# Conditioned low-rank mixture layer, then shared and top-6 routed experts

A Trainium2 kernel in raw Bass, and a series of changes to it. Each change is traced through the code, then its result is given.

The kernel runs 2048 tokens in four groups of 512. The tensor, scalar and vector engines mix the inputs, apply a mixture of eight low-rank maps, multiply each batch by condition weights streamed through the eight slots of `cw_s`, and choose six of 64 experts per token. Pool scatters token ids and weights into `table`; Pool gathers each expert's up to 384 tokens into `xg`, the engines, after a shared-expert pass, run the expert, and Pool accumulates three blocks of rows into `acc[0]` to `acc[2]` by indirect DMA. The sums are then loaded over `cT_all` and `cw_s`, added to `base` and stored. Every order between engines is a semaphore count: loads and stores add 16, compute instructions add 1, and `link` counts dependent vector instructions on `s_v`.

## The inputs

The reference program's inputs, by name, type and shape:

~~~text
x: float32 [64, 32, 256]
itok_B_0_7: int32 [64]
fside_8xS_0: float32 [8, 32]
itok_B_0_15: int32 [64]
L0_cond_weights: float32 [8, 32, 32]
L0_ffn_U: float32 [8, 256, 64]
L0_ffn_V: float32 [8, 64, 256]
L0_ffn_W1: float32 [256, 256]
L0_ffn_b1: float32 [256]
L0_ffn_W2: float32 [256, 8]
L0_ffn_b2: float32 [8]
L1_cond_W: float32 [16, 256, 256]
L1_cond_b: float32 [16, 256]
L1_ffn_gate_w: float32 [64, 256]
L1_ffn_w_gate: float32 [64, 176, 256]
L1_ffn_w_up: float32 [64, 176, 256]
L1_ffn_w_down: float32 [64, 256, 176]
L1_ffn_sh_gate: float32 [352, 256]
L1_ffn_sh_up: float32 [352, 256]
L1_ffn_sh_down: float32 [256, 352]
~~~

## The kernel

This version passes the check below.

~~~python
from contextlib import ExitStack
import concourse.bass as bass
from concourse import mybir
F32 = mybir.dt.float32
BF16 = mybir.dt.bfloat16
I32 = mybir.dt.int32
U32 = mybir.dt.uint32
ALU = mybir.AluOpType
ACT = mybir.ActivationFunctionType
AX = mybir.AxisListType
P = 128
B, S, D = 64, 32, 256
N = B * S
NS0, NS1 = 8, 16
K0, R0 = 8, 64
E, TOPK, F, FS = 64, 6, 176, 352
CAP = 2 * ((N * TOPK + E - 1) // E)
DC = D // P
G = 4
GT = N // G
TG = GT // P
TT = N // P
BG = B // G
BT = P // S
KR = K0 * R0
KC = KR // P
TJ = CAP // P
LROWS = P * E * TJ
FR, FT = P, F - P
CU = 64
WROW = DC * (FR + CU + FT + FR) + D
SCH = [(0, P), (P, P), (2 * P, FS - 2 * P)]
NW = 8
UE = 4
assert TJ * P == CAP and G * GT == N and BG % NW == 0
def program(nc, x, xT, idq0, idb0, idb1, w0, fs0, W1, b1, W2, b2, VT, UT, cW, cb, gT, wblk, wdt, sgu, sd, out):
    ctx = ExitStack()
    with ctx:
        def sb(name, shape, dt=F32):
            return ctx.enter_context(nc.sbuf_tensor(name, shape, dt))
        def sem(name):
            return ctx.enter_context(nc.semaphore(name))
        rows = nc.dram_tensor("token_rows", [N + P, D], F32).ap()
        table = nc.dram_tensor("slot_table", [LROWS, 2], I32).ap()
        acc = [nc.dram_tensor(f"acc{j}", [N + P, D], F32).ap() for j in range(TJ)]
        ident = sb("ident", [P, P])
        identb = sb("identb", [P, P], BF16)
        tri = sb("tri", [P, P], BF16)
        onesb = sb("onesb", [P, P], BF16)
        ones8 = sb("ones8", [NS0, P])
        sel = sb("sel", [3 * K0, KR], BF16)
        iota64 = sb("iota64", [P, E])
        e_off = sb("e_off", [P, E])
        pcol = sb("pcol", [P, 1])
        iota_i = sb("iota_i", [P, E], I32)
        e_off_i = sb("e_off_i", [P, E], I32)
        pcol_i = sb("pcol_i", [P, 1], I32)
        tokid = sb("tokid", [P, TT], I32)
        zrow = sb("zrow", [P, D])
        linit = sb("linit", [P, E * TJ, 2], I32)
        i_q0 = sb("i_q0", [P, TT], I32)
        f_q0 = sb("f_q0", [P, TT])
        i_b0 = sb("i_b0", [NS0, B], I32)
        i_b1 = sb("i_b1", [NS1, B], I32)
        f_b0 = sb("f_b0", [NS0, B])
        f_b1 = sb("f_b1", [NS1, B])
        oh1 = sb("oh1", [NS1, B])
        wall = sb("wall", [P, NS0, S])
        maskq = sb("maskq", [P, NS0, TT], U32)
        gath0 = sb("gath0", [P, TT, S])
        bd = sb("bd", [P, TT, P])
        fs_s = sb("fs_s", [NS0, S])
        bias0 = sb("bias0", [NS0, B, S])
        W1s = sb("W1s", [P, DC, D])
        b1s = sb("b1s", [P, DC])
        W2s = sb("W2s", [P, DC, K0])
        b2s = sb("b2s", [P, K0])
        VTs = sb("VTs", [P, DC, KR])
        UTs = sb("UTs", [P, KC, D])
        cbs = sb("cbs", [NS1, D])
        cbT = sb("cbT", [P, DC, B])
        gTs = sb("gTs", [P, DC, E])
        sgus = sb("sgus", [P, DC, 2, FS])
        sds = sb("sds", [P, len(SCH), D])
        base = sb("base", [P, TT, D])
        cT_all = sb("cT_all", [P, DC, N])
        x_g = sb("x_g", [P, TG, D])
        xT_g = sb("xT_g", [P, DC, GT])
        h0T = sb("h0T", [P, DC, GT])
        hT = sb("hT", [P, DC, GT])
        lg = sb("lg", [P, TG, K0])
        lgm = sb("lgm", [P, TG])
        alp = sb("alp", [P, TG, K0])
        alr = sb("alr", [P, TG, K0])
        als = sb("als", [P, TG, K0, 3], BF16)
        alT = sb("alT", [3 * K0, GT], BF16)
        spread = sb("spread", [P, 2, GT])
        z = sb("z", [P, KC, GT])
        x1T = sb("x1T", [P, DC, GT])
        cw_s = sb("cw_s", [P, NW, DC, D])
        cT = sb("cT", [P, DC, GT])
        ctok = sb("ctok", [P, TG, D])
        Ls = sb("Ls", [P, TG, E])
        Lm = sb("Lm", [P, TG, E])
        v8 = sb("v8", [P, TG, 8])
        i8 = sb("i8", [P, TG, 8], U32)
        i8f = sb("i8f", [P, TG, 8])
        v8m = sb("v8m", [P, TG, 8])
        zs = sb("zs", [P, TG])
        s6 = sb("s6", [P, TG])
        OH = sb("OH", [P, TOPK, TG * E])
        M = sb("M", [P, TG * E], BF16)
        mc = sb("mc", [P, TG + 1, E], BF16)
        sa = sb("sa", [P, TG * E])
        sbb = sb("sbb", [P, TG * E])
        sc = sb("sc", [P, TG * E])
        slf = sb("slf", [P, TOPK, TG])
        sli = sb("sli", [P, TOPK, TG], I32)
        pair = sb("pair", [P, TG, TOPK, 2], I32)
        sil = sb("sil", [P, len(SCH), GT])
        hs = sb("hs", [P, len(SCH), GT])
        lst = sb("lst", [P, E * TJ, 2], I32)
        wb = sb("wb", [P, 2, WROW])
        wt = sb("wt", [FT, 2, D])
        ids = sb("ids", [P, UE, TJ], I32)
        wcol = sb("wcol", [P, UE, TJ])
        xg = sb("xg", [P, 2, TJ, D])
        xgT = sb("xgT", [P, 2, DC, CAP])
        sg = sb("sg", [P, 2, CAP])
        hh = sb("hh", [P, 2, 2, CAP])
        yo = sb("yo", [P, 2, TJ, D])
        yin = [t[:, 0:TJ * TG * D].rearrange("p (j t d) -> p j t d", j=TJ, d=D)
               for t in (cT_all[:, :, :].rearrange("p k n -> p (k n)"), cw_s[:, :, :, :].rearrange("p s k n -> p (s k n)"))]
        bank = [ctx.enter_context(nc.psum_tensor(f"bank{i}", [P, 512], F32)) for i in range(8)]
        bankb = bank[1][:, :].bitcast(BF16)
        def gcol(b, k, lo, n):
            o = k * (FR + CU + FT + FR) + lo
            return wb[:, b, o:o + n]
        def g_first(b, k): return gcol(b, k, 0, FR)
        def rest(b, k): return gcol(b, k, FR, CU + FT)
        def u_first(b, k): return gcol(b, k, FR + CU + FT, FR)
        def down_first(b): return wb[:, b, WROW - D:WROW]
        s_tick = sem("tick")
        s_const = sem("consts_made")
        s_dve0 = sem("dve_setup")
        s_ids = sem("ids_loaded")
        s_wall = sem("mix_weights_loaded")
        s_w = sem("layer_weights_loaded")
        s_ws = sem("shared_weights_loaded")
        s_init = sem("scratch_initialised")
        s_cbp = sem("cond_bias_in_psum")
        s_cbT = sem("cond_bias_ready")
        s_x = sem("x_loaded")
        s_xT = sem("xT_loaded")
        s_pf = sem("pairs_free")
        s_mix = sem("mixed_in_psum")
        s_h0 = sem("h0_ready")
        s_hp = sem("hidden_in_psum")
        s_h = sem("hidden_ready")
        s_vx = sem("vx_in_psum")
        s_lp = sem("mixture_logits_in_psum")
        s_lr = sem("mixture_logits_read")
        s_e = sem("mixture_exp_in")
        s_eo = sem("mixture_exp_out")
        s_al = sem("alpha_split")
        s_aTp = sem("alphaT_in_psum")
        s_aT = sem("alphaT_ready")
        s_sp = sem("spread_in_psum")
        s_spr = sem("spread_ready")
        s_z = sem("z_ready")
        s_up = sem("u_in_psum")
        s_x1 = sem("x1_ready")
        s_x1p = sem("x1_rows_in_psum")
        s_base = sem("base_ready")
        s_cw = [sem(f"cond_weights_loaded{i}") for i in range(NW)]
        s_cwf = sem("cond_weights_used")
        s_c = sem("cond_ready")
        s_call = sem("cond_kept")
        s_cv = sem("sums_chain")
        s_ctp = sem("cond_rows_in_psum")
        s_ct = sem("cond_rows_ready")
        s_rows = sem("cond_rows_stored")
        s_rp = sem("router_logits_in_psum")
        s_rr = sem("router_logits_read")
        s_m8 = sem("router_shifted")
        s_m8e = sem("router_exp_out")
        s_M = sem("choice_mask_ready")
        s_rk = sem("rank_in_psum")
        s_rkr = sem("rank_read")
        s_pair = sem("pairs_ready")
        s_scat = sem("pairs_scattered")
        s_v = sem("vector_chain")
        s_sh = sem("shared_in_psum")
        s_sil = sem("shared_silu_ready")
        s_hs = sem("shared_hidden_ready")
        s_sdp = sem("shared_down_in_psum")
        s_sb = sem("shared_added")
        s_lst = sem("slot_table_loaded")
        s_wb = [sem(f"expert_weights_loaded{i}") for i in range(2)]
        s_ids2 = sem("slot_ids_copied")
        s_xg = [sem(f"tokens_gathered{i}") for i in range(2)]
        s_xp = sem("tokensT_in_psum")
        s_xs = sem("tokensT_ready_scalar")
        s_xv = sem("tokensT_ready_vector")
        s_gu = sem("gate_up_in_psum")
        s_sg = sem("silu_ready")
        s_hh = sem("expert_hidden_ready")
        s_dp = sem("down_in_psum")
        s_ys = sem("rows_ready_scalar")
        s_yv = sem("rows_ready_vector")
        s_acc = [sem(f"rows_added{j}") for j in range(TJ)]
        s_yin = [sem(f"sums_loaded{j}") for j in range(2)]
        s_fin = sem("output_ready")
        s_out = sem("output_stored")
        block = ctx.enter_context(nc.Block())
        ACC0 = 16
        PV = 28
        @block.sync
        def _(sp):
            sp.dma_start(i_q0[:, :], idq0).then_inc(s_ids, 16)
            sp.dma_start(i_b0[:, :], idb0).then_inc(s_ids, 16)
            sp.dma_start(i_b1[:, :], idb1).then_inc(s_ids, 16)
            for q in range(BT):
                sp.dma_start(wall[q * S:(q + 1) * S, :, :], w0.rearrange("n c d -> c n d")).then_inc(s_wall, 16)
            sp.dma_start(fs_s[:, :], fs0).then_inc(s_wall, 16)
            sp.dma_start(x_g[:, :, :], x[0:GT, :].rearrange("(t p) d -> p t d", p=P)).then_inc(s_x, 16)
            sp.dma_start(W1s[:, :, :], W1.rearrange("(k p) n -> p k n", p=P)).then_inc(s_w, 16)
            sp.dma_start(b1s[:, :], b1).then_inc(s_w, 16)
            sp.dma_start(W2s[:, :, :], W2.rearrange("(k p) n -> p k n", p=P)).then_inc(s_w, 16)
            sp.dma_start(b2s[:, :], b2.rearrange("(a n) -> a n", a=1).to_broadcast([P, K0])).then_inc(s_w, 16)
            sp.dma_start(VTs[:, :, :], VT.rearrange("(k p) n -> p k n", p=P)).then_inc(s_w, 16)
            sp.dma_start(xT_g[:, :, :], xT[:, 0:GT].rearrange("(k p) n -> p k n", p=P)).then_inc(s_xT, 16)
            sp.dma_start(UTs[:, :, :], UT.rearrange("(k p) n -> p k n", p=P)).then_inc(s_w, 16)
            sp.dma_start(cbs[:, :], cb).then_inc(s_w, 16)
            sp.dma_start(gTs[:, :, :], gT.rearrange("(k p) n -> p k n", p=P)).then_inc(s_w, 16)
            def cond_weights(n, slot):
                which = sp.value_load(i_b1[0:1, bass.ds(n, 1)], min_val=0, max_val=NS1 - 1)
                sp.dma_start(cw_s[:, slot, :, :], cW[bass.ds(which, 1), :, :].rearrange("a (k p) n -> p (a k) n", p=P))\
                  .then_inc(s_cw[slot], 16)
            sp.wait_ge(s_ids, 48)
            for n in range(NW):
                cond_weights(n, n)
            sp.dma_start(sgus[:, :, :, :], sgu.rearrange("(k p) a n -> p k a n", p=P)).then_inc(s_ws, 16)
            for c, (lo, n) in enumerate(SCH):
                sp.dma_start(sds[0:n, c, :], sd[lo:lo + n, :]).then_inc(s_ws, 16)
            sp.wait_ge(s_const, 4)
            sp.dma_start(table.rearrange("(p n) c -> p (n c)", p=P), linit[:, :, :].rearrange("p n c -> p (n c)")).then_inc(s_init, 16)
            sp.dma_start(rows[N:N + P, :], zrow[:, :]).then_inc(s_init, 16)
            def group(g, last):
                if not last:
                    sp.wait_ge(s_mix, 2 * g + 2)
                    sp.sem_inc(s_tick, 1)
                    sp.dma_start(x_g[:, :, :], x[bass.ds((g + 1) * GT, GT), :].rearrange("(t p) d -> p t d", p=P)).then_inc(s_x, 16)
                    sp.wait_ge(s_x1, 2 * g + 2)
                    sp.sem_inc(s_tick, 1)
                    sp.dma_start(xT_g[:, :, :], xT[:, bass.ds((g + 1) * GT, GT)].rearrange("(k p) n -> p k n", p=P)).then_inc(s_xT, 16)
                for m in range(BG - NW if last else BG):
                    sp.wait_ge(s_cwf, g * BG + m + 1)
                    sp.sem_inc(s_tick, 1)
                    cond_weights(g * BG + m + NW, m % NW)
                sp.wait_ge(s_ct, 2 * g + 2)
                sp.sem_inc(s_tick, 1)
                sp.dma_start(rows[bass.ds(g * GT, GT), :].rearrange("(t p) d -> p t d", p=P), ctok[:, :, :]).then_inc(s_rows, 16)
            with sp.Fori(0, G - 1) as g:
                group(g, False)
            group(G - 1, True)
            def weights(e, b):
                sp.dma_start(wb[:, b, :], wblk[bass.ds(e, 1), :, :].rearrange("a p n -> p (a n)")).then_inc(s_wb[b], 16)
                sp.dma_start(wt[:, b, :], wdt[bass.ds(e, 1), :, :].rearrange("a p n -> p (a n)")).then_inc(s_wb[b], 16)
            weights(0, 0)
            weights(1, 1)
            sp.wait_ge(s_scat, 16 * TOPK * TT)
            sp.dma_start(lst[:, :, :].rearrange("p n c -> p (n c)"), table.rearrange("(p n) c -> p (n c)", p=P)).then_inc(s_lst, 16)
            with sp.Fori(0, E // 2 - 1) as i:
                for b in range(2):
                    sp.wait_ge(s_dp, TJ * (2 * i + b + 1))
                    sp.sem_inc(s_tick, 1)
                    weights(2 * i + b + 2, b)
            for q in range(G):
                for j in range(TJ):
                    if q == 0:
                        sp.wait_ge(s_acc[j], ACC0 + 16 * E)
                if q >= 2:
                    sp.wait_ge(s_fin, q - 1)
                for j in range(TJ):
                    sp.dma_start(yin[q % 2][:, j, :, :], acc[j][q * GT:(q + 1) * GT, :].rearrange("(t p) d -> p t d", p=P)).then_inc(s_yin[q % 2], 16)
                if q >= 1:
                    sp.wait_ge(s_fin, q)
                    sp.dma_start(out[(q - 1) * GT:q * GT, :].rearrange("(t p) d -> p t d", p=P), base[:, (q - 1) * TG:q * TG, :]).then_inc(s_out, 16)
            sp.wait_ge(s_fin, G)
            sp.dma_start(out[(G - 1) * GT:G * GT, :].rearrange("(t p) d -> p t d", p=P), base[:, (G - 1) * TG:G * TG, :]).then_inc(s_out, 16)
            sp.wait_ge(s_out, 16 * G)
        @block.gpsimd
        def _(pool):
            pool.sem_inc(s_pf, 1)
            pool.memset(zrow[:, :], 0.0)
            pool.memset(linit[:, :, :], 0)
            pool.memset(ident[:, :], 0.0)
            pool.memset(tri[:, :], 1.0)
            pool.memset(sel[:, :], 1.0)
            pool.memset(onesb[:, :], 1.0)
            pool.memset(ones8[:, :], 1.0)
            pool.iota(e_off_i[:, :], [[TJ, E]], base=0, channel_multiplier=0)
            pool.iota(iota_i[:, :], [[1, E]], base=0, channel_multiplier=0)
            pool.iota(pcol_i[:, :], [[0, 1]], base=0, channel_multiplier=1)
            pool.iota(tokid[:, :], [[P, TT]], base=0, channel_multiplier=1).then_inc(s_const, 1)
            pool.wait_ge(s_const, 1)
            pool.affine_select(out=ident[:, :], in_=ident[:, :], compare_op=ALU.not_equal, fill=1.0, base=0,
                               pattern=[[-1, P]], channel_multiplier=1)
            pool.affine_select(out=tri[:, :], in_=tri[:, :], compare_op=ALU.is_gt, fill=0.0, base=0,
                               pattern=[[1, P]], channel_multiplier=-1).then_inc(s_const, 1)
            selv = sel[:, :].rearrange("p (k r) -> p k r", r=R0)
            pool.affine_select(out=selv, in_=selv, compare_op=ALU.is_ge, fill=0.0, base=0,
                               pattern=[[-3, K0], [0, R0]], channel_multiplier=1)
            pool.iota(linit[:, :, 0], [[0, E * TJ]], base=N, channel_multiplier=1).then_inc(s_const, 1)
            pool.wait_ge(s_const, 3)
            pool.affine_select(out=selv, in_=selv, compare_op=ALU.is_ge, fill=0.0, base=2,
                               pattern=[[3, K0], [0, R0]], channel_multiplier=-1)
            pool.tensor_copy(identb[:, :], ident[:, :]).then_inc(s_const, 1)
            for j in range(TJ):
                pool.dma_start(acc[j].rearrange("(p r) d -> p r d", p=P),
                               zrow[:, :].unsqueeze(1).to_broadcast([P, (N + P) // P, D])).then_inc(s_acc[j], 16)
            pool.wait_ge(s_init, 32)
            with pool.Fori(0, G) as g:
                pool.wait_ge(s_pair, g + 1)
                pool.sem_inc(s_tick, 1)
                for t in range(TG):
                    for k in range(TOPK):
                        pool.indirect_dma_start(table, bass.IndirectOffsetOnAxis(sli[:, k, t:t + 1], 0),
                                                pair[:, t, k, :], None, bounds_check=LROWS - 1, oob_is_err=False)\
                            .then_inc(s_scat, 16)
                pool.wait_ge(s_scat, (g + 1) * 16 * TOPK * TG)
                pool.sem_inc(s_pf, 1)
            def gathers(e, u):
                b = u % 2
                pool.tensor_copy(ids[:, u % UE, :], lst[:, bass.ds(e * TJ, TJ), 0]).then_inc(s_ids2, 1)
                pool.tensor_copy(wcol[:, u % UE, :], lst[:, bass.ds(e * TJ, TJ), 1].bitcast(F32)).then_inc(s_ids2, 1)
                pool.wait_ge(s_ids2, 2 * e + 2)
                pool.sem_inc(s_tick, 1)
                for j in range(TJ):
                    pool.indirect_dma_start(xg[:, b, j, :], None, rows, bass.IndirectOffsetOnAxis(ids[:, u % UE, j:j + 1], 0))\
                        .then_inc(s_xg[b], 16)
            def scatters(e, u):
                for j in range(TJ):
                    if j == 0:
                        pool.wait_ge(s_ys, e + 2)
                        pool.sem_inc(s_tick, 1)
                    else:
                        pool.wait_ge(s_yv, 2 * e + j + 2)
                    pool.wait_ge(s_acc[j], ACC0 + 16 * e)
                    pool.sem_inc(s_tick, 1)
                    pool.indirect_dma_start(acc[j], bass.IndirectOffsetOnAxis(ids[:, u % UE, j:j + 1], 0),
                                            yo[:, u % 2, j, :], None, compute_op=ALU.add).then_inc(s_acc[j], 16)
            pool.wait_ge(s_lst, 16)
            pool.wait_ge(s_rows, 16 * G)
            gathers(0, 0)
            def experts(e0, last):
                for u in range(UE):
                    e = e0 + u
                    if not (last and u == UE - 1):
                        pool.wait_ge(s_xp, 2 * e + 2)
                        pool.sem_inc(s_tick, 1)
                        gathers(e + 1, u + 1)
                    scatters(e, u)
            with pool.Fori(0, E // UE - 1) as i:
                experts(i * UE, False)
            experts(E - UE, True)
        @block.scalar
        def _(act):
            act.sem_inc(s_ys, 1)
            act.wait_ge(s_cbp, 1)
            act.activation(cbT[:, :, :].rearrange("p k b -> p (k b)"), bank[7][:, 0:DC * B], ACT.Copy).then_inc(s_cbT, 1)
            with act.Fori(0, G) as g:
                act.wait_ge(s_mix, 2 * g + 1)
                act.activation(h0T[:, 0, :], bank[0][:, :], ACT.Copy).then_inc(s_h0, 1)
                for c in range(DC):
                    act.wait_ge(s_hp, 2 * g + 1 + c)
                    act.activation(hT[:, c, :], bank[2 + c][:, :], ACT.Relu, bias=b1s[:, c:c + 1]).then_inc(s_h, 1)
                act.wait_ge(s_e, g + 1)
                act.activation(alp[:, :, :], lg[:, :, :], ACT.Exp).then_inc(s_eo, 1)
                act.wait_ge(s_aTp, g + 1)
                act.activation(alT[:, :], bankb[0:3 * K0, 0:GT], ACT.Copy).then_inc(s_aT, 1)
                for c in range(KC):
                    act.wait_ge(s_sp, KC * g + c + 1)
                    if c >= 2:
                        act.wait_ge(s_z, KC * g + c - 1)
                    act.activation(spread[:, c % 2, :], bank[2 + c % 2][:, :], ACT.Copy).then_inc(s_spr, 1)
                for h in range(2):
                    act.wait_ge(s_x1p, 2 * g + h + 1)
                    act.activation(base[:, bass.ds(g * TG + 2 * h, 2), :],
                                   bank[4 + h][:, :].rearrange("p (t d) -> p t d", d=D), ACT.Copy).then_inc(s_base, 1)
                act.wait_ge(s_c, 2 * g + 2)
                act.activation(cT_all[:, :, bass.ds(g * GT, GT)], cT[:, :, :], ACT.Copy).then_inc(s_call, 1)
                for h in range(2):
                    act.wait_ge(s_ctp, 2 * g + h + 1)
                    act.activation(ctok[:, 2 * h:2 * h + 2, :].rearrange("p t d -> p (t d)"), bank[h][:, :], ACT.Copy).then_inc(s_ct, 1)
                act.wait_ge(s_m8, g + 1)
                act.activation(Lm[:, :, :], Lm[:, :, :], ACT.Exp).then_inc(s_m8e, 1)
                act.activation(v8m[:, :, :], v8m[:, :, :], ACT.Exp).then_inc(s_m8e, 1)
                act.wait_ge(s_rows, 16 * g + 16)
            with act.Fori(0, G) as g:
                for c, (lo, n) in enumerate(SCH):
                    act.wait_ge(s_sh, len(SCH) * g + c + 1)
                    act.activation(sil[0:n, c, :], bank[2 * c][0:n, :], ACT.Silu).then_inc(s_sil, 1)
            def tokens(e, u):
                act.wait_ge(s_xp, 2 * e + 1)
                act.activation(xgT[:, u % 2, 0, :], bank[0][:, 0:CAP], ACT.Copy).then_inc(s_xs, 1)
            def expert(e, u, last):
                act.wait_ge(s_gu, 3 * e + 1)
                act.activation(sg[:, 0, :], bank[2][:, 0:CAP], ACT.Silu).then_inc(s_sg, 1)
                act.wait_ge(s_gu, 3 * e + 3)
                act.activation(sg[0:FT, 1, :], bank[4][0:FT, 0:CAP], ACT.Silu).then_inc(s_sg, 1)
                if not last:
                    tokens(e + 1, u + 1)
                act.wait_ge(s_ids2, 2 * e + 2)
                act.wait_ge(s_acc[0], ACC0 - 16 + 16 * e)
                act.wait_ge(s_dp, TJ * e + 1)
                act.activation(yo[:, u % 2, 0, :], bank[5][:, 0:D], ACT.Copy, scale=wcol[:, u % UE, 0:1]).then_inc(s_ys, 1)
            tokens(0, 0)
            with act.Fori(0, E // UE - 1) as i:
                for u in range(UE):
                    expert(i * UE + u, u, False)
            for u in range(UE):
                expert(E - UE + u, u, u == UE - 1)
        @block.vector
        def _(dve):
            v = nc.vector
            done = [0, 0]
            def link(ins, g=0):
                done[1] += 1
                ins.then_inc(s_v, 1)
                dve.wait_ge(s_v, g * PV + (done[0] + done[1]))
            dve.sem_inc(s_yv, 2)
            v.memset(mc[:, :, :], 0.0)
            v.memset(gath0[:, :, :], 0.0)
            v.memset(bd[:, :, :], 0.0)
            dve.wait_ge(s_const, 1)
            v.tensor_copy(iota64[:, :], iota_i[:, :])
            v.tensor_copy(e_off[:, :], e_off_i[:, :])
            link(v.tensor_copy(pcol[:, :], pcol_i[:, :]))
            dve.wait_ge(s_ids, 48)
            v.tensor_copy(f_q0[:, :], i_q0[:, :])
            v.tensor_copy(f_b0[:, :], i_b0[:, :])
            link(v.tensor_copy(f_b1[:, :], i_b1[:, :]))
            v.tensor_scalar(oh1[:, :], f_b1[:, :], pcol[0:NS1, 0:1], None, ALU.is_equal).then_inc(s_dve0, 1)
            link(v.tensor_scalar(f_b0[:, :], f_b0[:, :], pcol[0:NS0, 0:1], None, ALU.is_equal))
            dve.wait_ge(s_wall, 16 * (BT + 1))
            v.tensor_tensor(bias0[:, :, :], f_b0[:, :].unsqueeze(2).to_broadcast([NS0, B, S]),
                            fs_s[:, :].unsqueeze(1).to_broadcast([NS0, B, S]), ALU.mult)
            for n in range(NS0):
                last = v.tensor_scalar(maskq[:, n, :], f_q0[:, :], float(n), None, ALU.is_equal)
            link(last)
            for n in range(NS0):
                link(v.copy_predicated(gath0[:, :, :], maskq[:, n, :].unsqueeze(2).to_broadcast([P, TT, S]),
                                       wall[:, n, :].unsqueeze(1).to_broadcast([P, TT, S])))
            for q in range(BT):
                last = v.tensor_copy(bd[q * S:(q + 1) * S, :, q * S:(q + 1) * S], gath0[q * S:(q + 1) * S, :, :])
            last.then_inc(s_dve0, 1)
            done[0], done[1] = done[1], 0
            with dve.Fori(0, G) as g:
                done[1] = 0
                dve.wait_ge(s_mix, 2 * g + 2)
                v.tensor_copy(h0T[:, 1, :], bank[1][:, :]).then_inc(s_h0, 1)
                dve.wait_ge(s_lp, g + 1)
                link(v.tensor_tensor(lg[:, :, :], bank[0][:, 0:TG * K0].rearrange("p (t k) -> p t k", k=K0),
                                     b2s[:, :].unsqueeze(1).to_broadcast([P, TG, K0]), ALU.add), g)
                link(v.reduce_max(lgm[:, :], lg[:, :, :], AX.X), g)
                v.tensor_tensor(lg[:, :, :], lg[:, :, :], lgm[:, :].unsqueeze(2).to_broadcast([P, TG, K0]),
                                ALU.subtract).then_inc(s_e, 1)
                dve.wait_ge(s_eo, g + 1)
                link(v.reduce_sum(lgm[:, :], alp[:, :, :], AX.X), g)
                link(v.reciprocal(lgm[:, :], lgm[:, :]), g)
                link(v.tensor_tensor(alp[:, :, :], alp[:, :, :], lgm[:, :].unsqueeze(2).to_broadcast([P, TG, K0]), ALU.mult), g)
                link(v.tensor_copy(als[:, :, :, 0], alp[:, :, :]), g)
                link(v.tensor_tensor(alr[:, :, :], alp[:, :, :], als[:, :, :, 0], ALU.subtract), g)
                link(v.tensor_copy(als[:, :, :, 1], alr[:, :, :]), g)
                link(v.tensor_tensor(alr[:, :, :], alr[:, :, :], als[:, :, :, 1], ALU.subtract), g)
                v.tensor_copy(als[:, :, :, 2], alr[:, :, :]).then_inc(s_al, 1)
                for c in range(KC):
                    dve.wait_ge(s_vx, KC * g + c + 1)
                    dve.wait_ge(s_spr, KC * g + c + 1)
                    v.tensor_tensor(z[:, c, :], spread[:, c % 2, :], bank[4 + c][:, :], ALU.mult).then_inc(s_z, 1)
                dve.wait_ge(s_xT, 16 * g + 16)
                for c in range(DC):
                    dve.wait_ge(s_up, DC * g + c + 1)
                    v.tensor_tensor(x1T[:, c, :], xT_g[:, c, :], bank[c][:, :], ALU.add).then_inc(s_x1, 1)
                dve.wait_ge(s_cbT, 1)
                dve.wait_ge(s_cwf, BG * g + BG)
                for c in range(DC):
                    v.tensor_tensor(cT[:, c, :].rearrange("p (b s) -> p b s", s=S),
                                    bank[6 + c][:, :].rearrange("p (b s) -> p b s", s=S),
                                    cbT[:, c, bass.ds(g * BG, BG)].unsqueeze(2).to_broadcast([P, BG, S]), ALU.add).then_inc(s_c, 1)
                dve.wait_ge(s_rp, g + 1)
                link(v.tensor_copy(Ls[:, :, :].rearrange("p t e -> p (t e)"), bank[2][:, 0:TG * E]), g)
                dve.sem_inc(s_tick, 1)
                for t in range(TG):
                    last = v.max(v8[:, t, :], Ls[:, t, :])
                link(last, g)
                v.tensor_tensor(Lm[:, :, :], Ls[:, :, :], v8[:, :, 0:1].to_broadcast([P, TG, E]), ALU.subtract)
                v.tensor_tensor(v8m[:, :, :], v8[:, :, :], v8[:, :, 0:1].to_broadcast([P, TG, 8]), ALU.subtract).then_inc(s_m8, 1)
                for t in range(TG):
                    last = v.max_index(i8[:, t, :], v8[:, t, :], Ls[:, t, :])
                link(last, g)
                v.tensor_copy(mc[:, 0, :], mc[:, TG, :])
                link(v.tensor_copy(i8f[:, :, :], i8[:, :, :]), g)
                for k in range(TOPK):
                    last = v.tensor_tensor(OH[:, k, :].rearrange("p (t e) -> p t e", e=E),
                                           iota64[:, :].unsqueeze(1).to_broadcast([P, TG, E]),
                                           i8f[:, :, k:k + 1].to_broadcast([P, TG, E]), ALU.is_equal)
                link(last, g)
                with nc.allow_low_precision(reason="counts up to 16 are exact"):
                    link(v.reduce_sum(M[:, :], OH[:, :, :].rearrange("p k n -> p n k"), AX.X), g)
                    for t in range(TG):
                        last = v.tensor_tensor(mc[:, t + 1, :], mc[:, t, :], M[:, t * E:(t + 1) * E], ALU.add)
                        if t < TG - 1:
                            link(last, g)
                last.then_inc(s_M, 1)
                dve.wait_ge(s_m8e, 2 * g + 2)
                link(v.reduce_sum(zs[:, :], Lm[:, :, :], AX.X), g)
                link(v.reciprocal(zs[:, :], zs[:, :]), g)
                link(v.tensor_tensor(v8m[:, :, :], v8m[:, :, :], zs[:, :].unsqueeze(2).to_broadcast([P, TG, 8]), ALU.mult), g)
                link(v.reduce_sum(s6[:, :], v8m[:, :, 0:TOPK], AX.X), g)
                link(v.tensor_scalar(s6[:, :], s6[:, :], 1e-20, None, ALU.add), g)
                link(v.reciprocal(s6[:, :], s6[:, :]), g)
                dve.wait_ge(s_pf, g + 1)
                v.tensor_tensor(pair[:, :, :, 1].bitcast(F32), v8m[:, :, 0:TOPK],
                                s6[:, :].unsqueeze(2).to_broadcast([P, TG, TOPK]), ALU.mult)
                v.tensor_copy(pair[:, :, :, 0], tokid[:, bass.ds(g * TG, TG)].unsqueeze(2).to_broadcast([P, TG, TOPK]))
                dve.wait_ge(s_rk, g + 1)
                v.tensor_scalar(sa[:, :], bank[3][:, 0:TG * E], float(P), float(1 - LROWS), ALU.is_ge, ALU.mult)
                v.tensor_scalar(sbb[:, :], bank[3][:, 0:TG * E], float(2 * P), float(1 - LROWS), ALU.is_ge, ALU.mult)
                v.scalar_tensor_tensor(sc[:, :].rearrange("p (t e) -> p t e", e=E), bank[3][:, 0:TG * E].rearrange("p (t e) -> p t e", e=E),
                                       float(E * TJ), e_off[:, :].unsqueeze(1).to_broadcast([P, TG, E]), ALU.mult, ALU.add).then_inc(s_rkr, 1)
                dve.wait_ge(s_rkr, g + 1)
                link(v.tensor_tensor(sa[:, :], sa[:, :], sbb[:, :], ALU.add), g)
                link(v.tensor_tensor(sc[:, :], sc[:, :], sa[:, :], ALU.add), g)
                link(v.tensor_tensor(OH[:, :, :], OH[:, :, :], sc[:, :].unsqueeze(1).to_broadcast([P, TOPK, TG * E]), ALU.mult), g)
                link(v.reduce_sum(slf[:, :, :], OH[:, :, :].rearrange("p k (t e) -> p k t e", e=E), AX.X), g)
                v.tensor_copy(sli[:, :, :], slf[:, :, :]).then_inc(s_pair, 1)
                assert done[1] == PV, done
            dve.wait_ge(s_base, 2 * G)
            with dve.Fori(0, G) as g:
                for c, (lo, n) in enumerate(SCH):
                    dve.wait_ge(s_sil, len(SCH) * g + c + 1)
                    v.tensor_tensor(hs[0:n, c, :], sil[0:n, c, :], bank[2 * c + 1][0:n, :], ALU.mult).then_inc(s_hs, 1)
                for h in range(2):
                    dve.wait_ge(s_sdp, 2 * g + h + 1)
                    rows2 = base[:, bass.ds(g * TG + 2 * h, 2), :]
                    v.tensor_tensor(rows2, rows2, bank[6 + h][:, :].rearrange("p (t d) -> p t d", d=D), ALU.add).then_inc(s_sb, 1)
            def tokens(e, u):
                dve.wait_ge(s_xp, 2 * e + 2)
                v.tensor_copy(xgT[:, u % 2, 1, :], bank[1][:, 0:CAP]).then_inc(s_xv, 1)
            def expert(e, u, last):
                dve.wait_ge(s_sg, 2 * e + 1)
                dve.wait_ge(s_gu, 3 * e + 2)
                v.tensor_tensor(hh[:, u % 2, 0, :], sg[:, 0, :], bank[3][:, 0:CAP], ALU.mult).then_inc(s_hh, 1)
                dve.wait_ge(s_sg, 2 * e + 2)
                v.tensor_tensor(hh[0:FT, u % 2, 1, :], sg[0:FT, 1, :], bank[4][CU:CU + FT, 0:CAP], ALU.mult).then_inc(s_hh, 1)
                if not last:
                    tokens(e + 1, u + 1)
                dve.wait_ge(s_ids2, 2 * e + 2)
                for j in range(1, TJ):
                    dve.wait_ge(s_acc[j], ACC0 - 16 + 16 * e)
                    dve.wait_ge(s_dp, TJ * e + j + 1)
                    v.tensor_scalar(yo[:, u % 2, j, :], bank[5 + j][:, 0:D], wcol[:, u % UE, j:j + 1], None, ALU.mult).then_inc(s_yv, 1)
            tokens(0, 0)
            with dve.Fori(0, E // UE - 1) as i:
                for u in range(UE):
                    expert(i * UE + u, u, False)
            for u in range(UE):
                expert(E - UE + u, u, u == UE - 1)
            for q in range(G):
                dve.wait_ge(s_yin[q % 2], 16 * TJ * (q // 2 + 1))
                part = base[:, q * TG:(q + 1) * TG, :]
                for j in range(TJ):
                    last = v.tensor_tensor(part, part, yin[q % 2][:, j, :, :], ALU.add)
                    if j < TJ - 1:
                        last.then_inc(s_cv, 1)
                        dve.wait_ge(s_cv, q * (TJ - 1) + j + 1)
                last.then_inc(s_fin, 1)
        @block.tensor
        def _(pe):
            mm, tr = nc.tensor.matmul, nc.tensor.transpose
            pe.wait_ge(s_w, 16 * 8)
            pe.wait_ge(s_dve0, 2)
            pe.wait_ge(s_const, 4)
            for c in range(DC):
                last = mm(bank[7][:, c * B:(c + 1) * B], cbs[:, c * P:(c + 1) * P], oh1[:, :], start=True, stop=True)
            last.then_inc(s_cbp, 1)
            pe.wait_ge(s_cbT, 1)
            with pe.Fori(0, G) as g:
                pe.wait_ge(s_x, 16 * g + 16)
                for c in range(DC):
                    for t in range(TG):
                        o = bank[c][:, t * P:(t + 1) * P]
                        mm(o, x_g[:, t, c * P:(c + 1) * P], bd[:, bass.ds(g * TG + t, 1), :].rearrange("p a n -> p (a n)"),
                           start=True, stop=False)
                        last = mm(o, ones8[:, :], bias0[:, bass.ds((g * TG + t) * BT, BT), :].rearrange("p b s -> p (b s)"),
                                  start=False, stop=True)
                    last.then_inc(s_mix, 1)
                pe.wait_ge(s_h0, 2 * g + 2)
                for o in range(DC):
                    for c in range(DC):
                        last = mm(bank[2 + o][:, :], W1s[:, c, o * P:(o + 1) * P], h0T[:, c, :], start=c == 0, stop=c == DC - 1)
                    last.then_inc(s_hp, 1)
                def vx(o):
                    for c in range(DC):
                        last = mm(bank[4 + o][:, :], VTs[:, c, o * P:(o + 1) * P], h0T[:, c, :], start=c == 0, stop=c == DC - 1)
                    last.then_inc(s_vx, 1)
                vx(0)
                pe.wait_ge(s_h, 2 * g + 2)
                for t in range(TG):
                    for c in range(DC):
                        last = mm(bank[0][:, t * K0:(t + 1) * K0], hT[:, c, t * P:(t + 1) * P], W2s[:, c, :],
                                  start=c == 0, stop=c == DC - 1)
                last.then_inc(s_lp, 1)
                for o in range(1, KC):
                    vx(o)
                pe.wait_ge(s_al, g + 1)
                for t in range(TG):
                    last = tr(bankb[0:3 * K0, t * P:(t + 1) * P], als[:, t, :, :].rearrange("p k a -> p (k a)"), identb[:, :])
                last.then_inc(s_aTp, 1)
                pe.wait_ge(s_aT, g + 1)
                for c in range(KC):
                    if c >= 2:
                        pe.wait_ge(s_spr, KC * g + c - 1)
                    mm(bank[2 + c % 2][:, :], sel[:, c * P:(c + 1) * P], alT[:, :], start=True, stop=True).then_inc(s_sp, 1)
                pe.wait_ge(s_z, KC * g + KC)
                for o in range(DC):
                    for c in range(KC):
                        last = mm(bank[o][:, :], UTs[:, c, o * P:(o + 1) * P], z[:, c, :], start=c == 0, stop=c == KC - 1)
                    last.then_inc(s_up, 1)
                pe.wait_ge(s_x1, 2 * g + 2)
                for t in range(TG):
                    for c in range(DC):
                        last = tr(bank[4 + t // 2][:, (t % 2) * D + c * P:(t % 2) * D + (c + 1) * P], x1T[:, c, t * P:(t + 1) * P], ident[:, :])
                    if t % 2:
                        last.then_inc(s_x1p, 1)
                for m in range(BG):
                    pe.wait_ge(s_cw[m % NW], 16 * (BG // NW * g + m // NW + 1))
                    for o in range(DC):
                        for c in range(DC):
                            last = mm(bank[6 + o][:, m * S:(m + 1) * S], cw_s[:, m % NW, c, o * P:(o + 1) * P],
                                      x1T[:, c, m * S:(m + 1) * S], start=c == 0, stop=c == DC - 1)
                    last.then_inc(s_cwf, 1)
                pe.wait_ge(s_c, 2 * g + 2)
                for t in range(TG):
                    for c in range(DC):
                        last = mm(bank[2][:, t * E:(t + 1) * E], cT[:, c, t * P:(t + 1) * P], gTs[:, c, :], start=c == 0, stop=c == DC - 1)
                last.then_inc(s_rp, 1)
                for t in range(TG):
                    for c in range(DC):
                        last = tr(bank[t // 2][:, (t % 2) * D + c * P:(t % 2) * D + (c + 1) * P], cT[:, c, t * P:(t + 1) * P], ident[:, :])
                    if t % 2:
                        last.then_inc(s_ctp, 1)
                pe.wait_ge(s_M, g + 1)
                for t in range(TG):
                    mm(bank[3][:, t * E:(t + 1) * E], tri[:, :], M[:, t * E:(t + 1) * E], start=True, stop=False)
                    last = mm(bank[3][:, t * E:(t + 1) * E], onesb[:, :], mc[:, t, :], start=False, stop=True)
                last.then_inc(s_rk, 1)
                pe.wait_ge(s_ct, 2 * g + 2)
                pe.wait_ge(s_rkr, g + 1)
            pe.wait_ge(s_ws, 16 * (1 + len(SCH)))
            pe.wait_ge(s_call, G)
            with pe.Fori(0, G) as g:
                for s_, (lo, n) in enumerate(SCH):
                    for a in range(2):
                        for c in range(DC):
                            last = mm(bank[2 * s_ + a][0:n, :], sgus[:, c, a, lo:lo + n], cT_all[:, c, bass.ds(g * GT, GT)],
                                      start=c == 0, stop=c == DC - 1)
                    last.then_inc(s_sh, 1)
                pe.wait_ge(s_hs, len(SCH) * (g + 1))
                for t in range(TG):
                    for s_, (lo, n) in enumerate(SCH):
                        last = mm(bank[6 + t // 2][:, (t % 2) * D:(t % 2 + 1) * D], hs[0:n, s_, t * P:(t + 1) * P], sds[0:n, s_, :],
                                  start=s_ == 0, stop=s_ == len(SCH) - 1)
                    if t % 2:
                        last.then_inc(s_sdp, 1)
                pe.wait_ge(s_sb, 2 * g + 2)
            def run(e0, i2, last):
                for u in range(UE):
                    e = e0 + u
                    pe_expert(e, u, i2 + (u // 2 + 1), i2 + ((u + 1) // 2 + 1), last and u == UE - 1)
            def pe_expert(e, u, mine, nexts, last_one):
                b = u % 2
                pe.wait_ge(s_wb[b], 32 * mine)
                pe.wait_ge(s_xs, e + 1)
                pe.wait_ge(s_xv, e + 1)
                for o, w, n in ((2, g_first, FR), (3, u_first, FR), (4, rest, CU + FT)):
                    for c in range(DC):
                        last = mm(bank[o][0:n, 0:CAP], w(b, c), xgT[:, b, c, :], start=c == 0, stop=c == DC - 1)
                    last.then_inc(s_gu, 1)
                if not last_one:
                    pe_tokens(u + 1, nexts)
                pe.wait_ge(s_hh, 2 * e + 2)
                pe.wait_ge(s_ys, e + 1)
                pe.wait_ge(s_yv, 2 * e + 2)
                for j in range(TJ):
                    o = bank[5 + j][:, 0:D]
                    mm(o, hh[:, b, 0, j * P:(j + 1) * P], down_first(b), start=True, stop=False)
                    mm(o, hh[0:FT, b, 1, j * P:(j + 1) * P], wt[:, b, :], start=False, stop=True).then_inc(s_dp, 1)
            def pe_tokens(u, mine):
                b = u % 2
                pe.wait_ge(s_xg[b], 16 * TJ * mine)
                for c in range(DC):
                    for j in range(TJ):
                        last = tr(bank[c][:, j * P:(j + 1) * P], xg[:, b, j, c * P:(c + 1) * P], ident[:, :])
                    last.then_inc(s_xp, 1)
            pe_tokens(0, 1)
            with pe.Fori(0, E // UE - 1) as i:
                run(i * UE, i * (UE // 2), False)
            run(E - UE, (E - UE) // 2, True)
IN = ["x", "xT", "idq0", "idb0", "idb1", "w0", "fs0", "W1", "b1", "W2", "b2", "VT", "UT", "cW", "cb", "gT", "wblk", "wdt", "sgu", "sd"]
def kernel(x, itok_B_0_7, fside_8xS_0, itok_B_0_15, L0_cond_weights, L0_ffn_U, L0_ffn_V, L0_ffn_W1, L0_ffn_b1,
           L0_ffn_W2, L0_ffn_b2, L1_cond_W, L1_cond_b, L1_ffn_gate_w, L1_ffn_w_gate, L1_ffn_w_up, L1_ffn_w_down,
           L1_ffn_sh_gate, L1_ffn_sh_up, L1_ffn_sh_down):
    import numpy as np
    import concourse.bacc as bacc
    from concourse.bass_utils import run_bass_kernel_spmd
    x2 = np.asarray(x).reshape(N, D)
    ids0, ids1 = np.asarray(itok_B_0_7), np.asarray(itok_B_0_15)
    def packed(w_gate, w_up, w_down):
        g = np.asarray(w_gate).transpose(0, 2, 1).reshape(E, DC, P, F).transpose(0, 2, 1, 3)
        u = np.asarray(w_up).transpose(0, 2, 1).reshape(E, DC, P, F).transpose(0, 2, 1, 3)
        gap = np.zeros((E, P, DC, CU - FT), g.dtype)
        gu = np.concatenate([g, gap, u[..., FR:], u[..., :FR]], axis=3).reshape(E, P, WROW - D)
        d = np.asarray(w_down).transpose(0, 2, 1)
        return np.concatenate([gu, d[:, :FR]], axis=2), d[:, FR:]
    wblk, wdt = packed(L1_ffn_w_gate, L1_ffn_w_up, L1_ffn_w_down)
    arrays = {
        "x": x2, "xT": x2.T,
        "idq0": np.repeat(ids0.reshape(TT, BT).T, S, axis=0),
        "idb0": np.repeat(ids0.reshape(1, B), NS0, axis=0),
        "idb1": np.repeat(ids1.reshape(1, B), NS1, axis=0),
        "w0": L0_cond_weights, "fs0": fside_8xS_0,
        "W1": L0_ffn_W1, "b1": np.asarray(L0_ffn_b1).reshape(DC, P).T, "W2": L0_ffn_W2, "b2": L0_ffn_b2,
        "VT": np.asarray(L0_ffn_V).reshape(KR, D).T,
        "UT": np.asarray(L0_ffn_U).transpose(0, 2, 1).reshape(KR, D),
        "cW": L1_cond_W, "cb": L1_cond_b, "gT": np.asarray(L1_ffn_gate_w).T,
        "wblk": wblk, "wdt": wdt,
        "sgu": np.stack([np.asarray(L1_ffn_sh_gate).T, np.asarray(L1_ffn_sh_up).T], axis=1),
        "sd": np.asarray(L1_ffn_sh_down).T,
    }
    nc = bacc.Bacc("TRN2", target_bir_lowering=False, num_devices=1)
    aps = []
    for name in IN:
        a = np.ascontiguousarray(arrays[name])
        arrays[name] = a
        aps.append(nc.dram_tensor(f"in_{name}", a.shape, mybir.dt.from_np(a.dtype), kind="ExternalInput").ap())
    out = nc.dram_tensor("out_y", (N, D), F32, kind="ExternalOutput").ap()
    program(nc, *aps, out)
    r = run_bass_kernel_spmd(nc, [{f"in_{k}": a for k, a in arrays.items()}], core_ids=[0])
    return r.results[0]["out_y"].reshape(B, S, D)
~~~

## The check

Each version is built for the chip and then run in the instruction-level simulator with its race detector on. The run must end, and the outputs must be finite and agree with the reference within bounds. A version can fail by a data race (a PSUM bank conflict among them), a semaphore race, a deadlock, NaN or inf, wrong values, a read of memory that it has not written, or a refusal by the build. The simulator fills memory that was never written with NaN and refuses most reads of bytes that still belong to an earlier tile.

## Change 1, to the kernel above

~~~diff
--- before.py
+++ after.py
@@ -31,6 +31,8 @@
 WROW = DC * (FR + CU + FT + FR) + D
 SCH = [(0, P), (P, P), (2 * P, FS - 2 * P)]
 NW = 8
+ZR = 1024
+ZC = ZR * P // D
 UE = 4
 assert TJ * P == CAP and G * GT == N and BG % NW == 0
 def program(nc, x, xT, idq0, idb0, idb1, w0, fs0, W1, b1, W2, b2, VT, UT, cW, cb, gT, wblk, wdt, sgu, sd, out):
@@ -56,7 +58,7 @@
         e_off_i = sb("e_off_i", [P, E], I32)
         pcol_i = sb("pcol_i", [P, 1], I32)
         tokid = sb("tokid", [P, TT], I32)
-        zrow = sb("zrow", [P, D])
+        zrow = sb("zrow", [P, ZR])
         linit = sb("linit", [P, E * TJ, 2], I32)
         i_q0 = sb("i_q0", [P, TT], I32)
         f_q0 = sb("f_q0", [P, TT])
@@ -146,7 +148,6 @@
         s_ids = sem("ids_loaded")
         s_wall = sem("mix_weights_loaded")
         s_w = sem("layer_weights_loaded")
-        s_ws = sem("shared_weights_loaded")
         s_init = sem("scratch_initialised")
         s_cbp = sem("cond_bias_in_psum")
         s_cbT = sem("cond_bias_ready")
@@ -213,7 +214,7 @@
         s_fin = sem("output_ready")
         s_out = sem("output_stored")
         block = ctx.enter_context(nc.Block())
-        ACC0 = 16
+        ACC0 = 16 * (N // ZC + 1)
         PV = 28
         @block.sync
         def _(sp):
@@ -240,12 +241,16 @@
             sp.wait_ge(s_ids, 48)
             for n in range(NW):
                 cond_weights(n, n)
-            sp.dma_start(sgus[:, :, :, :], sgu.rearrange("(k p) a n -> p k a n", p=P)).then_inc(s_ws, 16)
+            sp.dma_start(sgus[:, :, :, :], sgu.rearrange("(k p) a n -> p k a n", p=P)).then_inc(s_w, 16)
             for c, (lo, n) in enumerate(SCH):
-                sp.dma_start(sds[0:n, c, :], sd[lo:lo + n, :]).then_inc(s_ws, 16)
+                sp.dma_start(sds[0:n, c, :], sd[lo:lo + n, :]).then_inc(s_w, 16)
             sp.wait_ge(s_const, 4)
             sp.dma_start(table.rearrange("(p n) c -> p (n c)", p=P), linit[:, :, :].rearrange("p n c -> p (n c)")).then_inc(s_init, 16)
-            sp.dma_start(rows[N:N + P, :], zrow[:, :]).then_inc(s_init, 16)
+            sp.dma_start(rows[N:N + P, :], zrow[:, 0:D]).then_inc(s_init, 16)
+            for j in range(TJ):
+                for c in range(N // ZC):
+                    sp.dma_start(acc[j][c * ZC:(c + 1) * ZC, :].rearrange("(p r) d -> p (r d)", p=P), zrow[:, :]).then_inc(s_acc[j], 16)
+                sp.dma_start(acc[j][N:N + P, :], zrow[:, 0:D]).then_inc(s_acc[j], 16)
             def group(g, last):
                 if not last:
                     sp.wait_ge(s_mix, 2 * g + 2)
@@ -317,9 +322,6 @@
             pool.affine_select(out=selv, in_=selv, compare_op=ALU.is_ge, fill=0.0, base=2,
                                pattern=[[3, K0], [0, R0]], channel_multiplier=-1)
             pool.tensor_copy(identb[:, :], ident[:, :]).then_inc(s_const, 1)
-            for j in range(TJ):
-                pool.dma_start(acc[j].rearrange("(p r) d -> p r d", p=P),
-                               zrow[:, :].unsqueeze(1).to_broadcast([P, (N + P) // P, D])).then_inc(s_acc[j], 16)
             pool.wait_ge(s_init, 32)
             with pool.Fori(0, G) as g:
                 pool.wait_ge(s_pair, g + 1)
@@ -581,7 +583,7 @@
         @block.tensor
         def _(pe):
             mm, tr = nc.tensor.matmul, nc.tensor.transpose
-            pe.wait_ge(s_w, 16 * 8)
+            pe.wait_ge(s_w, 16 * 9)
             pe.wait_ge(s_dve0, 2)
             pe.wait_ge(s_const, 4)
             for c in range(DC):
@@ -660,7 +662,7 @@
                 last.then_inc(s_rk, 1)
                 pe.wait_ge(s_ct, 2 * g + 2)
                 pe.wait_ge(s_rkr, g + 1)
-            pe.wait_ge(s_ws, 16 * (1 + len(SCH)))
+            pe.wait_ge(s_w, 16 * (9 + 1 + len(SCH)))
             pe.wait_ge(s_call, G)
             with pe.Fori(0, G) as g:
                 for s_, (lo, n) in enumerate(SCH):
~~~

The change moves the zeroing of `acc` from the Pool queue to the sync queue as several wide DMAs, sets `ACC0` to match, and counts the shared weights on `s_w` instead of `s_ws`. Two things are to be checked: whether `ACC0` equals what the zeroing DMAs add to each `s_acc[j]`, and whether the two `s_w` thresholds are reachable and cover the loads read behind them.

`ZC` is 1024 * 128 / 256 = 512, so each `acc[j]` gets `N // ZC` = 4 wide DMAs and one for `acc[j][N:N + P, :]`. Five DMAs add 80, and `ACC0 = 16 * (N // ZC + 1)` is 80, so each accumulate waits for all five. The waits on `ACC0 - 16 + 16 * e` begin at 64, which any four of the five meet, but they lie in the expert phase.

On `s_w` there are eight layer loads (`W1s`, `b1s`, `W2s`, `b2s`, `VTs`, `UTs`, `cbs`, `gTs`), one of `sgus` and three of `sds`: twelve loads, 192. The Trainium skill, page "DMA: Bandwidth & Descriptors", states that completion is not FIFO per issuing engine. So `pe.wait_ge(s_w, 16 * 9)`, 144, can be met by the eight layer loads and one shared load, or by five layer loads and all four shared ones. The matmuls behind it may read `cbs` or `W1s` before they land: a semaphore race.

A second fault is `16 * (9 + 1 + len(SCH))` = 208, above 192 and unreachable. It stands after PE's group loop, so the ambiguous first wait is met first.

Verdict: it fails with a semaphore race.

Result: the version failed with a semaphore race.

~~~text
SemaphoreRace: PE (I-2134) waits for semaphore $105 layer_weights_loaded >= 144, which can be met by SP (I-61) (incremented it to 16), SP (I-62) (incremented it to 32), SP (I-63) (incremented it to 48), SP (I-64) (incremented it to 64), SP (I-65) (incremented it to 80), SP (I-67) (incremented it to 96), SP (I-68) (incremented it to 112), SP (I-69) (incremented it to 128), SP (I-183) (incremented it to 144) and also by SP (I-64) (incremented it to 64), SP (I-65) (incremented it to 80), SP (I-67) (incremented it to 96), SP (I-68) (incremented it to 112), SP (I-69) (incremented it to 128), SP (I-183) (incremented it to 144), SP (I-184) (incremented it to 160), SP (I-185) (incremented it to 176), SP (I-186) (incremented it to 192): on hardware the wait may pass after either.
~~~

## Change 2, to the kernel above

~~~diff
--- before.py
+++ after.py
@@ -31,6 +31,8 @@
 WROW = DC * (FR + CU + FT + FR) + D
 SCH = [(0, P), (P, P), (2 * P, FS - 2 * P)]
 NW = 8
+ZR = 1024
+ZC = ZR * P // D
 UE = 4
 assert TJ * P == CAP and G * GT == N and BG % NW == 0
 def program(nc, x, xT, idq0, idb0, idb1, w0, fs0, W1, b1, W2, b2, VT, UT, cW, cb, gT, wblk, wdt, sgu, sd, out):
@@ -56,7 +58,7 @@
         e_off_i = sb("e_off_i", [P, E], I32)
         pcol_i = sb("pcol_i", [P, 1], I32)
         tokid = sb("tokid", [P, TT], I32)
-        zrow = sb("zrow", [P, D])
+        zrow = sb("zrow", [P, ZR])
         linit = sb("linit", [P, E * TJ, 2], I32)
         i_q0 = sb("i_q0", [P, TT], I32)
         f_q0 = sb("f_q0", [P, TT])
@@ -240,12 +242,16 @@
             sp.wait_ge(s_ids, 48)
             for n in range(NW):
                 cond_weights(n, n)
-            sp.dma_start(sgus[:, :, :, :], sgu.rearrange("(k p) a n -> p k a n", p=P)).then_inc(s_ws, 16)
+            sp.dma_start(sgus[:, :, :, :], sgu.rearrange("(k p) a n -> p k a n", p=P)).then_inc(s_w, 16)
             for c, (lo, n) in enumerate(SCH):
-                sp.dma_start(sds[0:n, c, :], sd[lo:lo + n, :]).then_inc(s_ws, 16)
+                sp.dma_start(sds[0:n, c, :], sd[lo:lo + n, :]).then_inc(s_w, 16)
             sp.wait_ge(s_const, 4)
             sp.dma_start(table.rearrange("(p n) c -> p (n c)", p=P), linit[:, :, :].rearrange("p n c -> p (n c)")).then_inc(s_init, 16)
-            sp.dma_start(rows[N:N + P, :], zrow[:, :]).then_inc(s_init, 16)
+            sp.dma_start(rows[N:N + P, :], zrow[:, 0:D]).then_inc(s_init, 16)
+            for j in range(TJ):
+                for c in range(N // ZC):
+                    sp.dma_start(acc[j][c * ZC:(c + 1) * ZC, :].rearrange("(p r) d -> p (r d)", p=P), zrow[:, :]).then_inc(s_acc[j], 16)
+                sp.dma_start(acc[j][N:N + P, :], zrow[:, 0:D]).then_inc(s_acc[j], 16)
             def group(g, last):
                 if not last:
                     sp.wait_ge(s_mix, 2 * g + 2)
@@ -317,9 +323,6 @@
             pool.affine_select(out=selv, in_=selv, compare_op=ALU.is_ge, fill=0.0, base=2,
                                pattern=[[3, K0], [0, R0]], channel_multiplier=-1)
             pool.tensor_copy(identb[:, :], ident[:, :]).then_inc(s_const, 1)
-            for j in range(TJ):
-                pool.dma_start(acc[j].rearrange("(p r) d -> p r d", p=P),
-                               zrow[:, :].unsqueeze(1).to_broadcast([P, (N + P) // P, D])).then_inc(s_acc[j], 16)
             pool.wait_ge(s_init, 32)
             with pool.Fori(0, G) as g:
                 pool.wait_ge(s_pair, g + 1)
@@ -581,7 +584,7 @@
         @block.tensor
         def _(pe):
             mm, tr = nc.tensor.matmul, nc.tensor.transpose
-            pe.wait_ge(s_w, 16 * 8)
+            pe.wait_ge(s_w, 16 * 9)
             pe.wait_ge(s_dve0, 2)
             pe.wait_ge(s_const, 4)
             for c in range(DC):
@@ -660,7 +663,7 @@
                 last.then_inc(s_rk, 1)
                 pe.wait_ge(s_ct, 2 * g + 2)
                 pe.wait_ge(s_rkr, g + 1)
-            pe.wait_ge(s_ws, 16 * (1 + len(SCH)))
+            pe.wait_ge(s_w, 16 * (9 + 1 + len(SCH)))
             pe.wait_ge(s_call, G)
             with pe.Fori(0, G) as g:
                 for s_, (lo, n) in enumerate(SCH):
~~~

The change moves the zeroing of `acc` to the sync queue, five DMAs per buffer from a wider `zrow`, and counts the shared weights on `s_w`, with `ACC0` kept at 16. Two things are to be checked: whether the two `s_w` thresholds match the loads counted there, and whether the waits built on `ACC0` hold each accumulate until `acc[j]` is zeroed and the previous accumulate has landed.

Eight layer loads add to `s_w`: `W1s`, `b1s`, `W2s`, `b2s`, `VTs`, `UTs`, `cbs` and `gTs`. The `sgus` load and three `sds` loads now add there too, so twelve loads bring 192. `pe.wait_ge(s_w, 16 * 9)` asks for 144. All twelve are issued without PE's help, and DMA engines finish independently, so 144 can come from several sets, such as `b2s` onward without `W1s`, `b1s` and `W2s`. PE may pass with operands still in flight, which is a semaphore race. The later wait, `16 * (9 + 1 + len(SCH))` = 208, exceeds 192 and can never be met.

The zeroing adds 5 * 16 = 80 to each `s_acc[j]`, while `ACC0` is 16. `pool.wait_ge(s_acc[j], ACC0 + 16 * e)` asks for 16 at `e` = 0 and 80 at `e` = 4, all of which zeroing alone supplies. Accumulates could start before the previous accumulate has landed, and the closing 1040 falls four accumulates short of 1104.

Those waits belong to the expert phase and after. The 144 wait is PE's first, so it is met first.

Verdict: it fails with a semaphore race.

Result: the version failed with a semaphore race.

~~~text
SemaphoreRace: PE (I-2118) waits for semaphore $105 layer_weights_loaded >= 144, which can be met by SP (I-61) (incremented it to 16), SP (I-62) (incremented it to 32), SP (I-63) (incremented it to 48), SP (I-64) (incremented it to 64), SP (I-65) (incremented it to 80), SP (I-67) (incremented it to 96), SP (I-68) (incremented it to 112), SP (I-69) (incremented it to 128), SP (I-183) (incremented it to 144) and also by SP (I-64) (incremented it to 64), SP (I-65) (incremented it to 80), SP (I-67) (incremented it to 96), SP (I-68) (incremented it to 112), SP (I-69) (incremented it to 128), SP (I-183) (incremented it to 144), SP (I-184) (incremented it to 160), SP (I-185) (incremented it to 176), SP (I-186) (incremented it to 192): on hardware the wait may pass after either.
~~~

## Change 3, to the kernel above

~~~diff
--- before.py
+++ after.py
@@ -122,9 +122,17 @@
         lst = sb("lst", [P, E * TJ, 2], I32)
         wb = sb("wb", [P, 2, WROW])
         wt = sb("wt", [FT, 2, D])
+        flags = sb("flags", [P, 3, E], I32)
+        third = sb("third", [P, E])
+        last_wait = sb("last_wait", [P, 1], I32)
+        seen = sb("seen", [P, E])
+        fl = sb("fl", [P, E])
+        xw_i = sb("xw_i", [P, E], I32)
+        ones16 = sb("ones16", [P, E])
         ids = sb("ids", [P, UE, TJ], I32)
         wcol = sb("wcol", [P, UE, TJ])
-        xg = sb("xg", [P, 2, TJ, D])
+        xg = cw_s[:, :, :, :].rearrange("p s k n -> p (s k n)")[:, 0:UE * TJ * D]\
+            .rearrange("p (u j d) -> p u j d", j=TJ, d=D)
         xgT = sb("xgT", [P, 2, DC, CAP])
         sg = sb("sg", [P, 2, CAP])
         hh = sb("hh", [P, 2, 2, CAP])
@@ -195,6 +203,10 @@
         s_hs = sem("shared_hidden_ready")
         s_sdp = sem("shared_down_in_psum")
         s_sb = sem("shared_added")
+        s_cnt = sem("choice_counts_in_psum")
+        s_flags = sem("flags_ready")
+        s_land = sem("rows_landed")
+        s_fl = sem("flags_chain")
         s_lst = sem("slot_table_loaded")
         s_wb = [sem(f"expert_weights_loaded{i}") for i in range(2)]
         s_ids2 = sem("slot_ids_copied")
~~~

The change makes `xg` a four-slot view of `cw_s` instead of a buffer of its own, and declares several buffers and semaphores that no engine uses yet. Two things are to be checked: whether every load and matmul read of `cw_s` as condition weights finishes before `gathers(0, 0)` writes `xg`, and whether the last transposes of `xg` finish before `yin[1]` is loaded over the same bytes.

`xg` spans 4 * 3 * 256 = 3072 of the 4096 elements per partition of `cw_s`; with `b = u % 2`, gathers and transposes touch only slots 0 and 1, elements 0 to 1535. Before `gathers(0, 0)` Pool waits for `s_rows` at 64, four finished stores. The fourth follows `s_ct` = 8, and those copies follow `s_ctp`, added by transposes behind all 64 batches' condition matmuls in PE's order. PE waited for every load of `cw_s` before reading it, eight per slot, ending at 128 on `s_cw`. So every load and read of condition weights is over.

`yin[1]` covers the first 3072 elements of `cw_s` and is loaded at `q` = 1. At `q` = 0 the sync engine waited for 16 + 16 * 64 = 1040 on all three `s_acc[j]`. Expert 63's accumulates follow its `yo` writes, which follow its `s_dp` counts, added by matmuls after its transposes on PE. All transposes of `xg` are finished.

The new buffers take 2052 bytes per partition where the old `xg` took 6144, and within the phase the `s_xp` and `s_xg` counts still separate the two slots.

Verdict: it passes the check.

Result: the version passed the check.
